# A change to a kernel

A Trainium2 kernel in Tile for eight cores. Each change is traced through the code before it is run; then its result is given, and at the end why.

## The inputs

From the reference program:

~~~python
kernel_name = 'mk_prb_d1_jaxref_r4_e6b66f'
~~~

The reference program's inputs, by name, type and shape, before any split over the cores:

~~~text
L0_attn_x: bfloat16 [1, 4096, 512]
L0_attn_W_attn: bfloat16 [1536, 512]
L0_attn_W_proj: bfloat16 [512, 512]
L0_attn_w_std: bfloat16 [16]
L0_attn_w_rec: bfloat16 [16]
L0_ffn_gate_w: bfloat16 [512, 1536]
L0_ffn_up_w: bfloat16 [512, 1536]
L0_ffn_down_w: bfloat16 [1536, 512]
L0_ffn_gate_scale: bfloat16 [1536]
L0_ffn_up_scale: bfloat16 [1536]
L0_ffn_down_scale: bfloat16 [512]
~~~

## The kernel

This version passes the check below.

~~~python
import concourse.tile as tile
import concourse.bass as bass
from concourse import mybir
from concourse.masks import make_identity
from concourse.kernels.custom_comms.mesh import tile_mesh_allgather_device, tile_mesh_alltoall_device
FP = mybir.dt.float32
BF = mybir.dt.bfloat16
U16 = mybir.dt.uint16
U32 = mybir.dt.uint32
BUD = 1.0
SHIFT = 60.0
LIM = 27.0
LO, HI = 1e-36, 1e30
ALU = mybir.AluOpType
AF = mybir.ActivationFunctionType
RG = [list(range(8))]
def input_shard_spec():
    ax = ("core_a", "core_b", "hbm")
    return {
        "L0_attn_w_std": (ax,),
        "L0_attn_w_rec": (ax,),
        "L0_ffn_gate_w": (("core_a", "core_b"), "hbm"),
        "L0_ffn_up_w": (("core_a", "core_b"), "hbm"),
        "L0_ffn_down_w": (("core_a", "core_b"), "hbm"),
    }
def kernel(tc, ins, outs):
    nc = tc.nc
    P = 128
    F = 256
    x2 = ins["L0_attn_x"][0]
    Wa = ins["L0_attn_W_attn"]
    Wp = ins["L0_attn_W_proj"]
    out2 = outs[0][0]
    pid = nc.partition_id()
    NCH, NS = 8, 4
    SC = 1.0 / (32.0 ** 0.5)
    ET = mybir.EngineType
    xrv = x2.rearrange("(s r p) c -> p s r c", p=P, r=8)
    with tc.sbuf_pool(name="const", bufs=1) as cp, \
         tc.sbuf_pool(name="work", bufs=3) as wp, \
         tc.sbuf_pool(name="pp", bufs=7) as ppool, \
         tc.psum_pool(name="psc", bufs=3) as psc, \
         tc.psum_pool(name="pso", bufs=1) as pso, \
         tc.psum_pool(name="psm", bufs=1) as psm, \
         tc.manual_schedule(engines={ET.PE, ET.Activation, ET.DVE, ET.Pool, ET.SP}):
        xres = cp.tile([P, NS, 512], BF, name="xres")
        def load_own(s):
            nc.sync.dma_start(out=xres[:, s, :], in_=xrv[:, s, bass.ds(pid, 1), :].rearrange("p o c -> p (o c)"))
        load_own(0)
        ident = cp.tile([P, P], BF, name="ident")
        make_identity(nc, ident[:])
        epst = cp.tile([P, 1], FP, name="epst")
        nc.gpsimd.memset(epst[:], 1e-5)
        dmy = cp.tile([P, 1], FP, name="dmy")
        nc.scalar.activation(dmy[:], epst[:], AF.Sqrt)
        hm = cp.tile([P, 2], FP, name="hm")
        nc.gpsimd.memset(hm[:, 1:2], 0.0)
        for i, lo in enumerate((24, 48, 72, 96, 104, 112, 120)):
            nc.gpsimd.affine_select(out=hm[:, 1:2], in_=hm[:, 1:2], pattern=[[0, 1]], compare_op=ALU.is_gt, fill=float(1 - i % 2), base=lo, channel_multiplier=-1)
        nc.gpsimd.tensor_scalar(hm[:, 0:1], hm[:, 1:2], -1.0, 1.0, op0=ALU.mult, op1=ALU.add)
        wraw = cp.tile([P, 512], BF, name="wraw")
        wsw = cp.tile([P, 512], BF, name="wsw")
        wvraw = cp.tile([64, 512], BF, name="wvraw")
        wsb = cp.tile([P, 2, 2], BF, name="wsb")
        wsr = cp.tile([P, 2], FP, name="wsr")
        for s in range(1, NS):
            load_own(s)
        nc.sync.dma_start(out=wraw[0:48, :], in_=Wa[bass.ds(pid * 48, 48), :])
        nc.sync.dma_start(out=wraw[48:96, :], in_=Wa[bass.ds(pid * 48 + 384, 48), :])
        nc.sync.dma_start(out=wsb[:, 0, :], in_=ins["L0_attn_w_std"][:].partition_broadcast(P))
        nc.sync.dma_start(out=wsb[:, 1, :], in_=ins["L0_attn_w_rec"][:].partition_broadcast(P))
        nc.sync.dma_start(out=wraw[96:112, :], in_=Wa[bass.ds(pid * 16 + 1280, 16), :])
        nc.sync.dma_start(out=wraw[112:128, :], in_=Wa[bass.ds(pid * 16 + 1408, 16), :])
        nc.sync.dma_start(out=wsw[112:128, :], in_=Wa[bass.ds(pid * 16 + 1280, 16), :])
        nc.sync.dma_start(out=wsw[96:112, :], in_=Wa[bass.ds(pid * 16 + 1408, 16), :])
        nc.sync.dma_start(out=wvraw[:, :], in_=Wa[bass.ds(pid * 64 + 768, 64), :])
        fraw = cp.tile([P, 3, 768], BF, name="fraw")
        nc.sync.dma_start(out=fraw[:, 0, :], in_=ins["L0_ffn_gate_w"][:])
        nc.sync.dma_start(out=fraw[:, 1, :], in_=ins["L0_ffn_up_w"][:])
        nc.sync.dma_start(out=fraw[:, 2, :].rearrange("p (k i) -> p k i", k=3), in_=ins["L0_ffn_down_w"][:].rearrange("(k p) i -> p k i", p=P))
        mask = cp.tile([P, P], BF, name="mask")
        nc.gpsimd.memset(mask[:], 1.0)
        nc.gpsimd.affine_select(out=mask[:], in_=mask[:], pattern=[[1, P]], compare_op=ALU.is_ge, fill=0.0, base=0, channel_multiplier=-1)
        shiftt = cp.tile([P, 1], FP, name="shiftt")
        nc.gpsimd.memset(shiftt[:], -SHIFT)
        wpr = cp.tile([P, 4, 512], BF, name="wpr")
        nc.sync.dma_start(out=wpr[:], in_=Wp[:].rearrange("(k p) c -> p k c", p=P))
        gsr = cp.tile([P, 2, 12], BF, name="gsr")
        nc.sync.dma_start(out=gsr[:, 0, :], in_=ins["L0_ffn_gate_scale"][:].rearrange("(b p) -> p b", p=P))
        nc.sync.dma_start(out=gsr[:, 1, :], in_=ins["L0_ffn_up_scale"][:].rearrange("(b p) -> p b", p=P))
        dsb = cp.tile([P, 512], BF, name="dsb")
        nc.sync.dma_start(out=dsb[:], in_=ins["L0_ffn_down_scale"][:].partition_broadcast(P))
        def mslot():
            return psm.tile([P, 512], FP, name="m", tag="m")[:]
        def mslot_bf(n):
            return mslot().bitcast(BF).rearrange("p (k t) -> p k t", k=4)[:, :, 0:n]
        own = cp.tile([P, NS, 4, P], BF, name="own")
        xA = cp.tile([P, 8, 512], BF, name="xA")
        xB = cp.tile([P, 8, 3 * 512], BF, name="xB")
        def xcols(j, k):
            s, r0 = j // 2, 4 * (j % 2)
            if s == 0:
                return xA[:, r0:r0 + 4, k * P:(k + 1) * P]
            o = (s - 1) * 512 + k * P
            return xB[:, r0:r0 + 4, o:o + P]
        QT = [cp.tile([P, 512], BF, name=f"QT{j}") for j in range(NCH)]
        KT = [cp.tile([P, 256], BF, name=f"KT{j}") for j in range(NCH)]
        Vx = [cp.tile([P, 4, 2, 33], BF, name=f"Vx{j}") for j in range(NCH)]
        for j in range(NCH):
            nc.gpsimd.memset(Vx[j][:, :, :, 32:33], 1.0)
        aall = cp.tile([P, 8, 3, 64], BF, name="aall")
        alast = {}
        wT = cp.tile([P, 4, 2, 2, 32], BF, name="wT")
        wvT = cp.tile([P, 4, 64], BF, name="wvT")
        wpT = cp.tile([P, 4, 512], BF, name="wpT")
        def ln_own(ss):
            m = len(ss)
            stats = wp.tile([P, 4, 6], FP, name="stats")
            mv = wp.tile([P, 4, 2], FP, name="mv")
            std = wp.tile([P, 4], FP, name="std")
            rstd = wp.tile([P, 4], FP, name="rstd")
            nmr = wp.tile([P, 4], FP, name="nmr")
            for i, s in enumerate(ss):
                nc.vector.bn_stats(out=stats[:, i, :], in_=xres[:, s, :])
            for i, s in enumerate(ss):
                nc.vector.bn_aggr(out=mv[:, i, :], in_=stats[:, i, :])
            nc.scalar.activation(std[:, 0:m], mv[:, 0:m, 1], AF.Sqrt, bias=epst[:])
            if m > 1:
                scale_w1()
            nc.vector.reciprocal(rstd[:, 0:m], std[:, 0:m])
            nc.vector.scalar_tensor_tensor(nmr[:, 0:m], mv[:, 0:m, 0], -1.0, rstd[:, 0:m], op0=ALU.mult, op1=ALU.mult)
            xns = []
            for i, s in enumerate(ss):
                xn = wp.tile([P, 512], BF, name="xn", bufs=4)
                nc.vector.tensor_scalar(xn[:], xres[:, s, :], rstd[:, i:i + 1], nmr[:, i:i + 1], op0=ALU.mult, op1=ALU.add)
                xns.append(xn)
            for i, s in enumerate(ss):
                pt = mslot_bf(P) if i == 0 else ring()[0].bitcast(BF).rearrange("p (k t) -> p k t", k=4)[:, :, 0:P]
                for k in range(4):
                    nc.tensor.transpose(pt[:, k, :], xns[i][:, k * P:(k + 1) * P], ident[:])
                if i % 2 == 0:
                    nc.vector.tensor_copy(own[:, s], pt)
                else:
                    nc.scalar.copy(own[:, s], pt)
        rowc = cp.tile([P, 2], FP, name="rowc")
        def scale_w1():
            um = cp.tile([P, 2], FP, name="um")
            wcl = cp.tile([P, 2], FP, name="wcl")
            nc.vector.tensor_scalar(wsr[:], wsb[:, :, 0], hm[:, 0:1], None, op0=ALU.mult)
            nc.vector.scalar_tensor_tensor(wsr[:], wsb[:, :, 1], hm[:, 1:2], wsr[:], op0=ALU.mult, op1=ALU.add)
            nc.vector.tensor_scalar(wcl[:], wsr[:], 1e-8, None, op0=ALU.max)
            nc.scalar.activation(rowc[:], wcl[:], AF.Sqrt)
            nc.scalar.activation(dmy[:], epst[:], AF.Exp)
            scale_w.um = um
        def scale_w():
            um = scale_w.um
            nc.vector.tensor_scalar(um[96:128, 0:1], wsr[96:128, 1:2], 0.1, None, op0=ALU.is_le)
            nc.vector.tensor_scalar(um[96:128, 1:2], wsr[96:128, 1:2], 0.1, None, op0=ALU.is_gt)
            nc.vector.tensor_tensor(rowc[96:128, :], rowc[96:128, :], um[96:128, :], op=ALU.mult)
            nc.vector.tensor_scalar(wraw[:], wraw[:], rowc[:, 0:1], None, op0=ALU.mult)
            nc.vector.scalar_tensor_tensor(wraw[96:128, :], wsw[96:128, :], rowc[96:128, 1:2], wraw[96:128, :], op0=ALU.mult, op1=ALU.add)
        def ring(n=1):
            t = psc.tile([P, 2, 512], FP, name="ps")
            return t[:, 0, :], t[:, 1, :]
        def prep_w():
            b0, b1 = ring()
            ptw = b0.bitcast(BF).rearrange("p (k t) -> p k t", k=4)[:, :, 0:P]
            ptv = b1.bitcast(BF).rearrange("p (k t) -> p k t", k=4)[:, :, 0:64]
            for k in range(4):
                nc.tensor.transpose(ptv[:, k, :], wvraw[:, k * P:(k + 1) * P], ident[0:64, 0:64])
            for k in range(4):
                nc.tensor.transpose(ptw[:, k, :], wraw[:, k * P:(k + 1) * P], ident[:])
            wTv = wT[:].rearrange("p k q h d -> p k (q h) d")
            nc.scalar.copy(wTv[:, :, :, 0:24], ptw[:, :, 0:96].rearrange("p k (q d) -> p k q d", q=4))
            nc.scalar.copy(wTv[:, :, :, 24:32], ptw[:, :, 96:128].rearrange("p k (q d) -> p k q d", q=4))
            nc.scalar.copy(wvT[:], ptv)
        EARLY = 3
        def prep_qk(j):
            if j < EARLY:
                pq, pvs[j] = ring()
            else:
                pq = mslot()
            for k in range(4):
                nc.tensor.matmul(pq.rearrange("p (r t) -> p r t", r=4), lhsT=wT[:, k].rearrange("p a b c -> p (a b c)"), rhs=xcols(j, k), start=(k == 0), stop=(k == 3))
            pk = pq[64:128, :].rearrange("p (a b t) -> p a b t", a=2, b=2)
            for par in range(2):
                nc.vector.tensor_scalar(KT[j][64 * par:64 * par + 64, :].rearrange("p (a t) -> p a t", a=2), pk[:, :, par, :], LIM, -LIM, op0=ALU.min, op1=ALU.max)
            nc.vector.tensor_scalar(QT[j][0:64, :], pq[0:64, :], LIM, -LIM, op0=ALU.min, op1=ALU.max)
            nc.vector.tensor_copy(QT[j][64:128, :], QT[j][0:64, :])
            yield 1.05
        pvs = {}
        def prep_v(j):
            pv = (pvs[j] if j < EARLY else mslot())[:, 0:F].rearrange("p (i d) -> p i d", i=4)
            for i in range(4):
                for k in range(4):
                    nc.tensor.matmul(pv[:, i, :], lhsT=xcols(j, k)[:, i, :], rhs=wvT[:, k, :], start=(k == 0), stop=(k == 3))
            nc.vector.tensor_copy(Vx[j][:, :, :, 0:32], pv.rearrange("p i (h d) -> p i h d", h=2))
            yield 0.55
        fe = wp.tile([P, 3 * 768], BF, name="fe", tag="yall", bufs=1)
        fall_ = cp.tile([P, 8, 3 * 768], BF, name="fall")
        fall = fall_[:]
        def quant():
            fr = fraw[:].rearrange("p a b -> p (a b)")
            nc.vector.tensor_scalar(fe[:].bitcast(U16), fr.bitcast(U16), 0x7F80, None, op0=ALU.bitwise_and)
            nc.vector.tensor_scalar(fe[:], fe[:], 2.0 ** -6, 24.0, op0=ALU.max, op1=ALU.mult)
            nc.vector.tensor_tensor(fr, fr, fe[:], op=ALU.add)
            nc.vector.tensor_tensor(fr, fr, fe[:], op=ALU.subtract)
            return fr
        base = [cp.tile([P, 512], FP, name=f"base{s}") for s in range(NS)]
        hT = cp.tile([P, 12, 512], BF, name="hT")
        def ffn():
            gsf = cp.tile([P, 12], FP, name="gsf")
            usf = cp.tile([P, 12], FP, name="usf")
            nc.vector.tensor_copy(gsf[:], gsr[:, 0, :])
            nc.vector.tensor_scalar(usf[:], gsr[:, 1, :], 0.5, None, op0=ALU.mult)
            def wblk(which, k, b):
                a = which * 768 + (b % 6) * P
                return fall[:, 2 * k + b // 6, a:a + P]
            def up(g, w):
                for b in range(2 * g, 2 * g + 2):
                    pu = mslot()
                    for k in range(4):
                        nc.tensor.matmul(pu.rearrange("p (s t) -> p s t", s=4), lhsT=wblk(1, k, b), rhs=own[:, :, k, :], start=(k == 0), stop=(k == 3))
                    nc.vector.scalar_tensor_tensor(hT[:, b, :], pu, usf[:, b:b + 1], w[:, b % 2, :], op0=ALU.mult, op1=ALU.mult)
                    yield 1.05
            prev = None
            for g in range(6):
                gb = wp.tile([P, 2, 512], BF, name="gb", bufs=2)
                th = wp.tile([P, 2, 512], BF, name="th", bufs=2)
                for b in range(2 * g, 2 * g + 2):
                    pg = mslot()
                    for k in range(4):
                        nc.tensor.matmul(pg.rearrange("p (s t) -> p s t", s=4), lhsT=wblk(0, k, b), rhs=own[:, :, k, :], start=(k == 0), stop=(k == 3))
                    nc.vector.tensor_scalar(gb[:, b % 2, :], pg, gsf[:, b:b + 1], None, op0=ALU.mult)
                    yield 1.05
                nc.scalar.activation(th[:], gb[:], AF.Tanh, scale=0.5)
                nc.vector.scalar_tensor_tensor(th[:], th[:], 1.0, gb[:], op0=ALU.add, op1=ALU.mult)
                if prev is not None:
                    yield from up(*prev)
                prev = (g, th)
            yield from up(*prev)
            for s in range(NS):
                pd = mslot()
                for b in range(12):
                    nc.tensor.matmul(pd.rearrange("p (r f) -> p r f", r=2), lhsT=hT[:, b, s * P:(s + 1) * P], rhs=fall[:, 2 * (b // 3):2 * (b // 3) + 2, 1536 + (b % 3) * F:1536 + (b % 3) * F + F], start=(b == 0), stop=(b == 11))
                    if b % 4 == 3 and b < 11:
                        yield 1.05
                nc.vector.tensor_tensor(base[s][:], pd, dsb[:], op=ALU.mult)
                nc.vector.tensor_tensor(base[s][:] if s < 3 else ysrc[:, 3, :], base[s][:], xres[:, s, :], op=ALU.add)
                yield 1.05
        def prep_proj():
            for o in range(2):
                pt = mslot_bf(256)
                for o2 in range(2):
                    for k in range(4):
                        nc.tensor.transpose(pt[:, k, o2 * P:(o2 + 1) * P], wpr[:, 2 * o + o2, k * P:(k + 1) * P], ident[:])
                nc.vector.tensor_copy(wpT[:, :, o * F:(o + 1) * F], pt)
                yield 0.55
        ar = cp.tile([P, 8, 192], BF, name="ar")
        ysrc = cp.tile([P, 4, 512], BF, name="ysrc")
        def exchange():
            tile_mesh_alltoall_device(tc, ar[:], aall[:].rearrange("p r s d -> p r (s d)"), replica_groups=RG)
        def project_tile(src, add_ap, dst, big):
            og = wp.tile([P, 512], BF, name="og", bufs=2)
            nc.vector.tensor_copy(og[:].rearrange("p (r d) -> p r d", r=8), src)
            b0, b1 = ring() if big else (mslot(), None)
            pt = b0.bitcast(BF).rearrange("p (k t) -> p k t", k=4)[:, :, 0:P]
            for k in range(4):
                nc.tensor.transpose(pt[:, k, :], og[:, k * P:(k + 1) * P], ident[:])
            aT = wp.tile([P, 4, P], BF, name="aT", bufs=2)
            if big:
                nc.scalar.copy(aT[:], pt)
            else:
                nc.vector.tensor_copy(aT[:], pt)
            yield 0.3
            pj = b1 if big else mslot()
            for k in range(4):
                nc.tensor.matmul(pj, lhsT=aT[:, k, :], rhs=wpT[:, k, :], start=(k == 0), stop=(k == 3))
                if k == 1 and not big:
                    yield 0.53
            nc.vector.tensor_tensor(dst, pj, add_ap, op=ALU.add)
            yield 0.53
        def finish():
            arv = ar[:].rearrange("p r (s d) -> p r s d", s=3)
            for s in range(3):
                yield from project_tile(arv[:, :, s, :], base[s][:], ysrc[:, s, :], False)
            dst = fall[:, :, 0:2048]
            tile_mesh_allgather_device(tc, dst, ysrc[:].rearrange("p s c -> p (s c)"), "R p f -> S p R f", replica_groups=RG)
            for s in range(3):
                nc.sync.dma_start(out=out2[1024 * s:1024 * (s + 1), :].rearrange("(r p) c -> p r c", p=P), in_=fall[:, :, 512 * s:512 * (s + 1)])
        rlall = cp.tile([P, 32, 2], FP, name="rlall")
        qm = cp.tile([P, 16], FP, name="qm")
        good0 = cp.tile([P, 1], FP, name="good0")
        nc.gpsimd.memset(qm[:], 0.0)
        def in_window(out, rl, tmp):
            nc.vector.tensor_scalar(tmp, rl, HI, None, op0=ALU.is_lt)
            nc.vector.scalar_tensor_tensor(out, rl, LO, tmp, op0=ALU.is_gt, op1=ALU.mult)
        def check_qk():
            for j in range(NCH):
                nc.vector.tensor_reduce(qm[0:64, j:j + 1], QT[j][0:64, :], axis=mybir.AxisListType.X, op=ALU.max, apply_absolute_value=True)
                nc.vector.tensor_reduce(qm[:, 8 + j:9 + j], KT[j][:], axis=mybir.AxisListType.X, op=ALU.max, apply_absolute_value=True)
                yield 0.3
        def check_rows():
            n = 60
            ta = cp.tile([P, 60], FP, name="ta")
            tb = cp.tile([P, 60], FP, name="tb")
            in_window(ta[:], rlall[:, 0:30].rearrange("p q h -> p (q h)"), tb[:])
            nc.vector.tensor_scalar(tb[:, 0:16], qm[:], LIM, None, op0=ALU.is_lt)
            nc.vector.tensor_tensor(ta[:, 0:16], ta[:, 0:16], tb[:, 0:16], op=ALU.mult)
            nc.vector.tensor_reduce(good0[:], ta[:], axis=mybir.AxisListType.X, op=ALU.min)
            yield 0.1
        def flag(oc):
            w = 128
            ta = cp.tile([P, 8, 4], FP, name="fa")
            tb = cp.tile([P, 8, 4], FP, name="fb")
            g = cp.tile([P, 1], FP, name="fg")
            ones = cp.tile([P, 1], FP, name="ones")
            fi = cp.tile([1, 1], mybir.dt.int32, name="fi")
            nc.gpsimd.memset(ones[:], 1.0)
            in_window(ta[:], oc[:, :, w:w + 4], tb[:])
            nc.vector.tensor_tensor(ta[:], ta[:], oc[:, :, w + 4:w + 8], op=ALU.mult)
            nc.vector.tensor_reduce(g[:], ta[:].rearrange("p a b -> p (a b)"), axis=mybir.AxisListType.X, op=ALU.min)
            pf = mslot()[0:1, 0:1]
            nc.tensor.matmul(pf, lhsT=g[:], rhs=ones[:], start=True, stop=True)
            nc.vector.tensor_scalar(fi[:], pf, 127.5, None, op0=ALU.is_lt)
            return nc.values_load(fi[0:1, 0:1], min_val=0, max_val=1)
        def fallback():
            for j in range(NCH):
                pq = ring()[0]
                for k in range(4):
                    nc.tensor.matmul(pq.rearrange("p (r t) -> p r t", r=4), lhsT=wT[:, k].rearrange("p a b c -> p (a b c)"), rhs=xcols(j, k), start=(k == 0), stop=(k == 3))
                pk = pq[64:128, :].rearrange("p (a b t) -> p a b t", a=2, b=2)
                for par in range(2):
                    nc.vector.tensor_copy(KT[j][64 * par:64 * par + 64, :].rearrange("p (a t) -> p a t", a=2), pk[:, :, par, :])
                nc.vector.tensor_copy(QT[j][0:64, :], pq[0:64, :])
                nc.vector.tensor_copy(QT[j][64:128, :], QT[j][0:64, :])
            neg = cp.tile([P, P], FP, name="neg")
            nc.gpsimd.memset(neg[:], 0.0)
            nc.gpsimd.affine_select(out=neg[:], in_=neg[:], pattern=[[-1, P]], compare_op=ALU.is_ge, fill=-1e30, base=0, channel_multiplier=1)
            af = cp.tile([P, 8, 4, 64], BF, name="af")
            mx = cp.tile([P, 8], FP, name="mx")
            nm = cp.tile([P, 1], FP, name="nm")
            rf = cp.tile([P, 1], FP, name="rf")
            for qt in range(32):
                ntile = qt // 8 + 1
                def stile(h, g):
                    ps = psc.tile([P, 2, 512], FP, name="ps")
                    kts = [[kt for kt in range(8 * g + par, min(8 * g + 8, qt + 1), 2)] for par in range(2)]
                    for par in range(2):
                        r = 64 * par + 32 * h
                        for kt in kts[par]:
                            c = (kt - 8 * g) // 2 * P
                            nc.tensor.matmul(ps[:, par, c:c + P], lhsT=QT[qt // 4][r:r + 32, (qt % 4) * P:(qt % 4 + 1) * P], rhs=KT[kt // 4][r:r + 32, (kt % 4) // 2 * P:(kt % 4) // 2 * P + P], start=True, stop=True, skip_group_check=True)
                            if kt == qt:
                                nc.vector.tensor_tensor(ps[:, par, c:c + P], ps[:, par, c:c + P], neg[:], op=ALU.add)
                    return ps, kts
                for h in range(2):
                    n = 0
                    for g in range(ntile):
                        ps, kts = stile(h, g)
                        for par in range(2):
                            if kts[par]:
                                nc.vector.tensor_reduce(mx[:, n:n + 1], ps[:, par, 0:P * len(kts[par])], axis=mybir.AxisListType.X, op=ALU.max)
                                n += 1
                    nc.vector.tensor_reduce(nm[:], mx[:, 0:n], axis=mybir.AxisListType.X, op=ALU.max)
                    nc.vector.tensor_scalar(nm[:], nm[:], -SC, None, op0=ALU.mult)
                    po = pso.tile([P, 4, 2, 33], FP, name="po")[:, 0, 0, :]
                    for g in range(ntile):
                        ps, kts = stile(h, g)
                        p = ppool.tile([P, 2, 512], BF, name="pt")
                        pt = mslot().bitcast(BF).rearrange("p (a t) -> p a t", t=P)
                        order = []
                        for par in range(2):
                            if kts[par]:
                                w = P * len(kts[par])
                                nc.scalar.activation(p[:, par, 0:w], ps[:, par, 0:w], AF.Exp, scale=SC, bias=nm[:])
                                order += [(kt, par, i * P) for i, kt in enumerate(kts[par])]
                        for a, (kt, par, c) in enumerate(order):
                            nc.tensor.transpose(pt[:, a, :], p[:, par, c:c + P], ident[:])
                        pT = ppool.tile([P, 2, 512], BF, name="pt")[:].rearrange("p a (b t) -> p (a b) t", t=P)
                        nc.vector.tensor_copy(pT[:, 0:len(order), :], pt[:, 0:len(order), :])
                        for a, (kt, par, c) in enumerate(order):
                            nc.tensor.matmul(po, lhsT=pT[:, a, :], rhs=Vx[kt // 4][:, kt % 4, h, :], start=(g == 0 and a == 0), stop=(g == ntile - 1 and a == len(order) - 1))
                    nc.vector.reciprocal(rf[:], po[:, 32:33])
                    nc.vector.tensor_scalar(af[:, qt % 8, qt // 8, 32 * h:32 * h + 32], po[:, 0:32], rf[:], None, op0=ALU.mult)
            arf = cp.tile([P, 8, 4, 64], BF, name="arf")
            tile_mesh_alltoall_device(tc, arf[:].rearrange("p r s d -> p r (s d)"), af[:].rearrange("p r s d -> p r (s d)"), replica_groups=RG)
            for s in range(NS):
                for _ in project_tile(arf[:, :, s, :], base[s][:] if s < 3 else ysrc[:, 3, :], ysrc[:, s, :], False):
                    pass
            tile_mesh_allgather_device(tc, fall[:, :, 0:2048], ysrc[:].rearrange("p s c -> p (s c)"), "R p f -> S p R f", replica_groups=RG)
            for s in range(NS):
                nc.sync.dma_start(out=out2[1024 * s:1024 * (s + 1), :].rearrange("(r p) c -> p r c", p=P), in_=fall[:, :, 512 * s:512 * (s + 1)])
        def gather_o(b):
            q0, nq = blocks[b]
            w = nq // P * 64 + (8 if b == 8 else 0)
            oc = cp.tile([P, 8, w], BF, name=f"oc{b}")
            tile_mesh_allgather_device(tc, oc[:], alast[b][:], "R p f -> S p R f", replica_groups=RG)
            return oc
        def project(b, oc, big):
            q0, nq = blocks[b]
            ocv = oc[:, :, 0:nq // P * 64].rearrange("p r (q d) -> p q r d", d=64)
            gens = []
            for i in range(nq // P):
                t = q0 // P + i
                yo = wp.tile([P, 512], BF, name="yo", bufs=4)
                def one(i=i, t=t, yo=yo):
                    yield from project_tile(ocv[:, i], fall[:, t - 24, 1536:2048], yo[:], big)
                    nc.sync.dma_start(out=out2[P * t:P * (t + 1), :], in_=yo[:])
                gens.append(one())
            if big:
                for _ in range(3):
                    for g in gens:
                        next(g, None)
                yield 0.0
            else:
                for g in gens:
                    yield from g
        blocks = [(512 * j, 512) for j in range(7)] + [(3584, 256), (3840, 256)]
        bursts = []
        for b, (q0, nq) in enumerate(blocks):
            nkt = (q0 + nq) // P
            step = 2 if nq == 512 else 4
            for k0 in range(0, nkt, step):
                tiles = []
                for par in range(2):
                    ents = []
                    for kt in range(k0 + par, min(k0 + step, nkt), 2):
                        off = max(kt * P - q0, 0)
                        ents.append((kt, len(ents) * nq, off, nq - off))
                    tiles.append(ents)
                bursts.append((b, k0 == 0, k0 + step >= nkt, tiles))
        pss, pts, pos = {}, {}, {}
        def scores(i):
            b, _, _, tiles = bursts[i]
            q0, nq = blocks[b]
            j, qo = q0 // 512, q0 % 512
            pss[i] = [psc.tile([P, 2, 512], FP, name="ps") for _ in range(2)]
            nent = max(len(t) for t in tiles)
            for e in range(nent):
                for par in range(2):
                    if e >= len(tiles[par]):
                        continue
                    kt, c, off, n = tiles[par][e]
                    kc = ((kt % 4) // 2) * P
                    for h in range(2):
                        r = 64 * par + 32 * h
                        nc.tensor.matmul(pss[i][par][:, h, c:c + n], lhsT=KT[kt // 4][r:r + 32, kc:kc + P], rhs=QT[j][r:r + 32, qo + off:qo + nq], start=True, stop=True, skip_group_check=True)
        def exps(i):
            b, _, _, tiles = bursts[i]
            q0, nq = blocks[b]
            pts[i] = []
            for par in range(2):
                p = ppool.tile([P, 2, 512], BF, name="pt")
                kt, c, off, n = tiles[par][-1]
                w = c + n
                nc.scalar.activation(p[:, :, 0:w], pss[i][par][:, :, 0:w], AF.Exp, scale=SC, bias=shiftt[:])
                for kt, c, off, n in tiles[par]:
                    if kt * P >= q0:
                        nc.vector.tensor_tensor(p[:, :, c:c + P], p[:, :, c:c + P], mask[:].rearrange("p (o f) -> p o f", o=1).broadcast_to([P, 2, P]), op=ALU.mult)
                pts[i].append(p)
        def av(i):
            b, first, last, tiles = bursts[i]
            q0, nq = blocks[b]
            nb4 = nq // P
            if first:
                pos[b] = pso.tile([P, 4, 2, 33], FP, name="po")
            po = pos[b]
            for par in range(2):
                for kt, c, off, n in tiles[par]:
                    for qb in range(off // P, nb4):
                        for h in range(2):
                            a = c + qb * P - off
                            nc.tensor.matmul(po[:, qb, h, :], lhsT=pts[i][par][:, h, a:a + P], rhs=Vx[kt // 4][:, kt % 4, h, :], start=(first and par == 0 and kt == 0 and qb == 0 and h == 0), stop=(kt == q0 // P + qb), skip_group_check=True)
            if last:
                rl = rlall[:, q0 // P:q0 // P + nb4].rearrange("p q (h o) -> p q h o", o=1)
                nc.vector.reciprocal(rl, po[:, 0:nb4, :, 32:33])
                if q0 < 3072:
                    j = q0 // 512
                    dst = aall[:, 4 * (j % 2):4 * (j % 2) + 4, j // 2, :]
                else:
                    w = nb4 * 64
                    alast[b] = cp.tile([P, w + 8 if b == 8 else w], BF, name=f"al{b}")
                    if b == 8:
                        nc.vector.tensor_copy(alast[b][:, w:w + 4], rlall[:, 30:32].rearrange("p q h -> p (q h)"))
                        nc.vector.tensor_copy(alast[b][:, w + 4:w + 8], good0[:].broadcast_to([P, 4]))
                    dst = alast[b][:, 0:w].rearrange("p (q d) -> p q d", d=64)
                nc.vector.tensor_tensor(dst.rearrange("p q (h d) -> p q h d", h=2), po[:, 0:nb4, :, 0:32], rl.broadcast_to([P, nb4, 2, 32]), op=ALU.mult)
        from collections import deque
        queue = deque()
        done = set()
        now = [0]
        def run(budget=None, until=None, force=False, only=None):
            t = 0.0
            while queue:
                if until is not None and until in done:
                    return t
                if budget is not None and t >= budget:
                    return t
                idx = next((i for i, q in enumerate(queue) if (only is None or q[0] == only) and (force or q[2] <= now[0])), None)
                if idx is None:
                    return t
                name, g, _ = queue[idx]
                try:
                    t += next(g)
                except StopIteration:
                    done.add(name)
                    del queue[idx]
            return t
        def add(name, g, ready=0):
            queue.append((name, g, ready))
        lnq = {}
        with tc.collective(replica_groups=RG, shared_outs=[xA[:], xB[:], fall], sems=3) as cc:
            ln_own([0])
            inc = cc.remote_dma_broadcast_einops(xA[:], own[:, 0].rearrange("p k t -> p (k t)"), remote_sem=cc.sems[0], repeat="R p f -> S p R f")
            cc.wait_inc(cc.sems[0], inc, acquire=[xA[:]])
            ln_own([1, 2, 3])
            inc = cc.remote_dma_broadcast_einops(xB[:], own[:, 1:4].rearrange("p s k t -> p (s k t)"), remote_sem=cc.sems[1], repeat="R p f -> S p R f")
            cc.wait_inc(cc.sems[1], inc, acquire=[xB[:]])
            scale_w()
            prep_w()
            fr = quant()
            inc = cc.remote_dma_broadcast_einops(fall, fr, remote_sem=cc.sems[2], repeat="R p f -> S p R f")
            cc.wait_inc(cc.sems[2], inc, acquire=[fall])
        for j in range(NCH):
            add(("qk", j), prep_qk(j))
            add(("v", j), prep_v(j))
            if j == 3:
                add("proj", prep_proj())
        add("ffn", ffn())
        add("cqk", check_qk())
        run(until=("qk", 0))
        scores(0)
        run(until=("qk", 1), only=("qk", 1))
        credit = 0.0
        nb = len(bursts)
        ocl = []
        def after(i):
            b, _, last, _ = bursts[i]
            if not last:
                return
            if b == 5:
                exchange()
                add("fin", finish(), now[0] + 6)
            elif b >= 6:
                oc = gather_o(b)
                add(("pj", b), project(b, oc, b == 8), now[0] + (7 if b == 6 else 4))
                if b == 7:
                    run(until="cqk")
                    add("crow", check_rows())
                    run(until="crow", only="crow")
                if b == 8:
                    ocl.append(oc)
        for i in range(nb):
            now[0] = i
            exps(i)
            if i + 1 < nb:
                if bursts[i + 1][1]:
                    run(until=("qk", blocks[bursts[i + 1][0]][0] // 512))
                scores(i + 1)
            last = i >= nb - 1
            if not last:
                credit += BUD
                credit -= run(budget=min(credit, 0.1))
            if i > 0:
                if bursts[i - 1][2]:
                    run(until=("v", blocks[bursts[i - 1][0]][0] // 512))
                av(i - 1)
                after(i - 1)
            if not last:
                credit = min(credit - run(budget=min(credit, 0.1)), 1.0)
        av(nb - 1)
        after(nb - 1)
        run(force=True)
        bad = flag(ocl[0])
        with tc.If(bad > 0):
            fallback()
~~~

## The check

Each version is built for the chip and then run in the instruction-level simulator with its race detector on. The run must end, and the outputs must be finite and agree with the reference within bounds. A version can fail by a data race, a semaphore race, a deadlock, NaN or inf, wrong values, a read of memory that it has not written, or a refusal by the build. The simulator fills memory that was never written with NaN and refuses most reads of bytes that still belong to an earlier tile. Tile gives a tile its slot at its first write; tiles of one tag take their slots in the order in which the code first writes them, while other ready work may be reordered; a deadlock over slots is found when the kernel is built. The race detector takes semaphore waits and drains, with what follows from them, as order. Queue order serves between TensorE's matmuls and transposes, except in the row-tile case below; on another engine it does not order a compute instruction's write after an earlier compute instruction's read, whatever the distance. It also counts as data races, when nothing orders them, two engines on one PSUM bank and 32-partition quadrant, reads included; two matmuls from different row tiles of one tiling mode into one bank and quadrant; and two Pool instructions in which different Q7 cores both read or both write the same 16 partitions, the cores being counted from each operand's start partition. A wait on an engine's compute instruction covers its earlier compute instructions. Most reads of SBUF or PSUM bytes last written under another tensor's name are refused, padding included.

## Change 1, to the kernel above

~~~diff
--- before.py
+++ after.py
@@ -63,6 +63,8 @@
         wvraw = cp.tile([64, 512], BF, name="wvraw")
         wsb = cp.tile([P, 2, 2], BF, name="wsb")
         wsr = cp.tile([P, 2], FP, name="wsr")
+        fraw = cp.tile([P, 3, 768], BF, name="fraw")
+        nc.sync.dma_start(out=fraw[:, 0, :], in_=ins["L0_ffn_gate_w"][:])
         for s in range(1, NS):
             load_own(s)
         nc.sync.dma_start(out=wraw[0:48, :], in_=Wa[bass.ds(pid * 48, 48), :])
@@ -74,8 +76,6 @@
         nc.sync.dma_start(out=wsw[112:128, :], in_=Wa[bass.ds(pid * 16 + 1280, 16), :])
         nc.sync.dma_start(out=wsw[96:112, :], in_=Wa[bass.ds(pid * 16 + 1408, 16), :])
         nc.sync.dma_start(out=wvraw[:, :], in_=Wa[bass.ds(pid * 64 + 768, 64), :])
-        fraw = cp.tile([P, 3, 768], BF, name="fraw")
-        nc.sync.dma_start(out=fraw[:, 0, :], in_=ins["L0_ffn_gate_w"][:])
         nc.sync.dma_start(out=fraw[:, 1, :], in_=ins["L0_ffn_up_w"][:])
         nc.sync.dma_start(out=fraw[:, 2, :].rearrange("p (k i) -> p k i", k=3), in_=ins["L0_ffn_down_w"][:].rearrange("(k p) i -> p k i", p=P))
         mask = cp.tile([P, P], BF, name="mask")
@@ -196,34 +196,27 @@
                     nc.tensor.matmul(pv[:, i, :], lhsT=xcols(j, k)[:, i, :], rhs=wvT[:, k, :], start=(k == 0), stop=(k == 3))
             nc.vector.tensor_copy(Vx[j][:, :, :, 0:32], pv.rearrange("p i (h d) -> p i h d", h=2))
             yield 0.55
-        fe = wp.tile([P, 3 * 768], BF, name="fe", tag="yall", bufs=1)
         fall_ = cp.tile([P, 8, 3 * 768], BF, name="fall")
         fall = fall_[:]
-        def quant():
-            fr = fraw[:].rearrange("p a b -> p (a b)")
-            nc.vector.tensor_scalar(fe[:].bitcast(U16), fr.bitcast(U16), 0x7F80, None, op0=ALU.bitwise_and)
-            nc.vector.tensor_scalar(fe[:], fe[:], 2.0 ** -6, 24.0, op0=ALU.max, op1=ALU.mult)
-            nc.vector.tensor_tensor(fr, fr, fe[:], op=ALU.add)
-            nc.vector.tensor_tensor(fr, fr, fe[:], op=ALU.subtract)
+        fe = wp.tile([P, 1536], BF, name="fe", tag="fe", bufs=1)
+        def quant(lo, n):
+            fr = fraw[:].rearrange("p a b -> p (a b)")[:, lo:lo + n]
+            f = fe[:, 0:n]
+            nc.gpsimd.tensor_scalar(f.bitcast(U16), fr.bitcast(U16), 0x7F80, None, op0=ALU.bitwise_and)
+            nc.gpsimd.tensor_scalar(f, f, 2.0 ** -6, 24.0, op0=ALU.max, op1=ALU.mult)
+            nc.gpsimd.tensor_tensor(fr, fr, f, op=ALU.add)
+            nc.gpsimd.tensor_tensor(fr, fr, f, op=ALU.subtract)
             return fr
         base = [cp.tile([P, 512], FP, name=f"base{s}") for s in range(NS)]
         hT = cp.tile([P, 12, 512], BF, name="hT")
-        def ffn():
-            gsf = cp.tile([P, 12], FP, name="gsf")
-            usf = cp.tile([P, 12], FP, name="usf")
+        def wblk(which, k, b):
+            a = which * 768 + (b % 6) * P
+            return fall[:, 2 * k + b // 6, a:a + P]
+        gsf = cp.tile([P, 12], FP, name="gsf")
+        usf = cp.tile([P, 12], FP, name="usf")
+        def gate():
             nc.vector.tensor_copy(gsf[:], gsr[:, 0, :])
             nc.vector.tensor_scalar(usf[:], gsr[:, 1, :], 0.5, None, op0=ALU.mult)
-            def wblk(which, k, b):
-                a = which * 768 + (b % 6) * P
-                return fall[:, 2 * k + b // 6, a:a + P]
-            def up(g, w):
-                for b in range(2 * g, 2 * g + 2):
-                    pu = mslot()
-                    for k in range(4):
-                        nc.tensor.matmul(pu.rearrange("p (s t) -> p s t", s=4), lhsT=wblk(1, k, b), rhs=own[:, :, k, :], start=(k == 0), stop=(k == 3))
-                    nc.vector.scalar_tensor_tensor(hT[:, b, :], pu, usf[:, b:b + 1], w[:, b % 2, :], op0=ALU.mult, op1=ALU.mult)
-                    yield 1.05
-            prev = None
             for g in range(6):
                 gb = wp.tile([P, 2, 512], BF, name="gb", bufs=2)
                 th = wp.tile([P, 2, 512], BF, name="th", bufs=2)
@@ -234,11 +227,14 @@
                     nc.vector.tensor_scalar(gb[:, b % 2, :], pg, gsf[:, b:b + 1], None, op0=ALU.mult)
                     yield 1.05
                 nc.scalar.activation(th[:], gb[:], AF.Tanh, scale=0.5)
-                nc.vector.scalar_tensor_tensor(th[:], th[:], 1.0, gb[:], op0=ALU.add, op1=ALU.mult)
-                if prev is not None:
-                    yield from up(*prev)
-                prev = (g, th)
-            yield from up(*prev)
+                nc.vector.scalar_tensor_tensor(hT[:, 2 * g:2 * g + 2, :], th[:], 1.0, gb[:], op0=ALU.add, op1=ALU.mult)
+        def ffn():
+            for b in range(12):
+                pu = mslot()
+                for k in range(4):
+                    nc.tensor.matmul(pu.rearrange("p (s t) -> p s t", s=4), lhsT=wblk(1, k, b), rhs=own[:, :, k, :], start=(k == 0), stop=(k == 3))
+                nc.vector.scalar_tensor_tensor(hT[:, b, :], pu, usf[:, b:b + 1], hT[:, b, :], op0=ALU.mult, op1=ALU.mult)
+                yield 1.05
             for s in range(NS):
                 pd = mslot()
                 for b in range(12):
@@ -260,30 +256,40 @@
         ysrc = cp.tile([P, 4, 512], BF, name="ysrc")
         def exchange():
             tile_mesh_alltoall_device(tc, ar[:], aall[:].rearrange("p r s d -> p r (s d)"), replica_groups=RG)
-        def project_tile(src, add_ap, dst, big):
-            og = wp.tile([P, 512], BF, name="og", bufs=2)
-            nc.vector.tensor_copy(og[:].rearrange("p (r d) -> p r d", r=8), src)
-            b0, b1 = ring() if big else (mslot(), None)
-            pt = b0.bitcast(BF).rearrange("p (k t) -> p k t", k=4)[:, :, 0:P]
-            for k in range(4):
-                nc.tensor.transpose(pt[:, k, :], og[:, k * P:(k + 1) * P], ident[:])
-            aT = wp.tile([P, 4, P], BF, name="aT", bufs=2)
-            if big:
-                nc.scalar.copy(aT[:], pt)
-            else:
-                nc.vector.tensor_copy(aT[:], pt)
-            yield 0.3
-            pj = b1 if big else mslot()
-            for k in range(4):
-                nc.tensor.matmul(pj, lhsT=aT[:, k, :], rhs=wpT[:, k, :], start=(k == 0), stop=(k == 3))
-                if k == 1 and not big:
+        def project_tiles(srcs, adds, dsts, big, post=None):
+            n = len(srcs)
+            ogs = []
+            for src in srcs:
+                og = wp.tile([P, 512], BF, name="og", bufs=4)
+                nc.vector.tensor_copy(og[:].rearrange("p (r d) -> p r d", r=8), src)
+                ogs.append(og)
+            yield 0.1
+            for a in range(0, n, 2):
+                m = min(2, n - a)
+                bk = ring() if big else (mslot(), None)
+                pt = bk[0].bitcast(BF).rearrange("p (i k t) -> p i k t", i=2, k=4)
+                for i in range(m):
+                    for k in range(4):
+                        nc.tensor.transpose(pt[:, i, k, :], ogs[a + i][:, k * P:(k + 1) * P], ident[:])
+                aT = wp.tile([P, 2, 4, P], BF, name="aT", bufs=2)
+                if big:
+                    nc.scalar.copy(aT[:, 0:m], pt[:, 0:m])
+                else:
+                    nc.vector.tensor_copy(aT[:, 0:m], pt[:, 0:m])
+                yield 0.55
+                for i in range(m):
+                    pj = ring()[0] if big else mslot()
+                    for k in range(4):
+                        nc.tensor.matmul(pj, lhsT=aT[:, i, k, :], rhs=wpT[:, k, :], start=(k == 0), stop=(k == 3))
+                        if k == 1 and not big:
+                            yield 0.53
+                    nc.vector.tensor_tensor(dsts[a + i], pj, adds[a + i], op=ALU.add)
+                    if post:
+                        post(a + i)
                     yield 0.53
-            nc.vector.tensor_tensor(dst, pj, add_ap, op=ALU.add)
-            yield 0.53
         def finish():
             arv = ar[:].rearrange("p r (s d) -> p r s d", s=3)
-            for s in range(3):
-                yield from project_tile(arv[:, :, s, :], base[s][:], ysrc[:, s, :], False)
+            yield from project_tiles([arv[:, :, s, :] for s in range(3)], [base[s][:] for s in range(3)], [ysrc[:, s, :] for s in range(3)], False)
             dst = fall[:, :, 0:2048]
             tile_mesh_allgather_device(tc, dst, ysrc[:].rearrange("p s c -> p (s c)"), "R p f -> S p R f", replica_groups=RG)
             for s in range(3):
@@ -323,7 +329,7 @@
             pf = mslot()[0:1, 0:1]
             nc.tensor.matmul(pf, lhsT=g[:], rhs=ones[:], start=True, stop=True)
             nc.vector.tensor_scalar(fi[:], pf, 127.5, None, op0=ALU.is_lt)
-            return nc.values_load(fi[0:1, 0:1], min_val=0, max_val=1)
+            return lambda: nc.values_load(fi[0:1, 0:1], min_val=0, max_val=1)
         def fallback():
             for j in range(NCH):
                 pq = ring()[0]
@@ -385,9 +391,8 @@
                     nc.vector.tensor_scalar(af[:, qt % 8, qt // 8, 32 * h:32 * h + 32], po[:, 0:32], rf[:], None, op0=ALU.mult)
             arf = cp.tile([P, 8, 4, 64], BF, name="arf")
             tile_mesh_alltoall_device(tc, arf[:].rearrange("p r s d -> p r (s d)"), af[:].rearrange("p r s d -> p r (s d)"), replica_groups=RG)
-            for s in range(NS):
-                for _ in project_tile(arf[:, :, s, :], base[s][:] if s < 3 else ysrc[:, 3, :], ysrc[:, s, :], False):
-                    pass
+            for _ in project_tiles([arf[:, :, s, :] for s in range(NS)], [base[s][:] if s < 3 else ysrc[:, 3, :] for s in range(NS)], [ysrc[:, s, :] for s in range(NS)], False):
+                pass
             tile_mesh_allgather_device(tc, fall[:, :, 0:2048], ysrc[:].rearrange("p s c -> p (s c)"), "R p f -> S p R f", replica_groups=RG)
             for s in range(NS):
                 nc.sync.dma_start(out=out2[1024 * s:1024 * (s + 1), :].rearrange("(r p) c -> p r c", p=P), in_=fall[:, :, 512 * s:512 * (s + 1)])
@@ -400,22 +405,11 @@
         def project(b, oc, big):
             q0, nq = blocks[b]
             ocv = oc[:, :, 0:nq // P * 64].rearrange("p r (q d) -> p q r d", d=64)
-            gens = []
-            for i in range(nq // P):
-                t = q0 // P + i
-                yo = wp.tile([P, 512], BF, name="yo", bufs=4)
-                def one(i=i, t=t, yo=yo):
-                    yield from project_tile(ocv[:, i], fall[:, t - 24, 1536:2048], yo[:], big)
-                    nc.sync.dma_start(out=out2[P * t:P * (t + 1), :], in_=yo[:])
-                gens.append(one())
-            if big:
-                for _ in range(3):
-                    for g in gens:
-                        next(g, None)
-                yield 0.0
-            else:
-                for g in gens:
-                    yield from g
+            t0, nt = q0 // P, nq // P
+            yos = [wp.tile([P, 512], BF, name="yo", bufs=4) for _ in range(nt)]
+            def store(i):
+                nc.sync.dma_start(out=out2[P * (t0 + i):P * (t0 + i + 1), :], in_=yos[i][:])
+            yield from project_tiles([ocv[:, i] for i in range(nt)], [fall[:, t0 + i - 24, 1536:2048] for i in range(nt)], [y[:] for y in yos], big, store)
         blocks = [(512 * j, 512) for j in range(7)] + [(3584, 256), (3840, 256)]
         bursts = []
         for b, (q0, nq) in enumerate(blocks):
@@ -490,6 +484,14 @@
         queue = deque()
         done = set()
         now = [0]
+        aux = deque([["gate", gate()]])
+        def run_aux():
+            while aux:
+                try:
+                    return next(aux[0][1])
+                except StopIteration:
+                    aux.popleft()
+            return None
         def run(budget=None, until=None, force=False, only=None):
             t = 0.0
             while queue:
@@ -510,24 +512,31 @@
         def add(name, g, ready=0):
             queue.append((name, g, ready))
         lnq = {}
-        with tc.collective(replica_groups=RG, shared_outs=[xA[:], xB[:], fall], sems=3) as cc:
+        with tc.collective(replica_groups=RG, shared_outs=[xA[:], xB[:], fall], sems=4) as cc:
             ln_own([0])
             inc = cc.remote_dma_broadcast_einops(xA[:], own[:, 0].rearrange("p k t -> p (k t)"), remote_sem=cc.sems[0], repeat="R p f -> S p R f")
             cc.wait_inc(cc.sems[0], inc, acquire=[xA[:]])
+            fr = quant(0, 768)
+            inc = cc.remote_dma_broadcast_einops(fall[:, :, 0:768], fr, remote_sem=cc.sems[3], repeat="R p f -> S p R f")
+            cc.wait_inc(cc.sems[3], inc, acquire=[fall[:, :, 0:768]])
             ln_own([1, 2, 3])
             inc = cc.remote_dma_broadcast_einops(xB[:], own[:, 1:4].rearrange("p s k t -> p (s k t)"), remote_sem=cc.sems[1], repeat="R p f -> S p R f")
             cc.wait_inc(cc.sems[1], inc, acquire=[xB[:]])
             scale_w()
             prep_w()
-            fr = quant()
-            inc = cc.remote_dma_broadcast_einops(fall, fr, remote_sem=cc.sems[2], repeat="R p f -> S p R f")
-            cc.wait_inc(cc.sems[2], inc, acquire=[fall])
+            fr = quant(768, 1536)
+            inc = cc.remote_dma_broadcast_einops(fall[:, :, 768:2304], fr, remote_sem=cc.sems[2], repeat="R p f -> S p R f")
+            cc.wait_inc(cc.sems[2], inc, acquire=[fall[:, :, 768:2304]])
         for j in range(NCH):
             add(("qk", j), prep_qk(j))
             add(("v", j), prep_v(j))
             if j == 3:
                 add("proj", prep_proj())
-        add("ffn", ffn())
+        def up_down():
+            while run_aux() is not None:
+                yield 1.05
+            yield from ffn()
+        add("ffn", up_down())
         add("cqk", check_qk())
         run(until=("qk", 0))
         scores(0)
@@ -568,10 +577,15 @@
                 av(i - 1)
                 after(i - 1)
             if not last:
-                credit = min(credit - run(budget=min(credit, 0.1)), 1.0)
+                t = run_aux() if i >= 1 and credit > -1.0 else None
+                if t is None:
+                    t = run(budget=min(credit, 0.1))
+                credit = min(credit - t, 1.0)
         av(nb - 1)
         after(nb - 1)
+        run(force=True, only=("pj", 7))
+        bad = flag(ocl[0])
         run(force=True)
-        bad = flag(ocl[0])
+        bad = bad()
         with tc.If(bad > 0):
             fallback()
~~~

### Trace

1. Hunks, in order.
- `fraw` and its gate load move ahead of the later `load_own` calls.
- `fe` shrinks to 1536 columns under tag "fe". `quant(lo, n)` moves from DVE to Pool.
- `ffn` splits into `gate()` (matmuls, tanh, write `hT`) and `ffn()` (up in place on `hT`, then down). `gsf`, `usf` and `wblk` move out.
- `project_tile` becomes `project_tiles`: "og" bufs 4, aT `[P,2,4,P]`, two tiles per transpose bank. `finish`, `fallback` and `project` follow it.
- `flag` returns a lambda.
- `aux`, `run_aux` and `up_down` are new, and the second half of each trip calls `run_aux` first.
- `sems=4`, with two broadcasts into column ranges of `fall`.
- At the end come `run(force=True, only=("pj", 7))`, `flag`, and the rest of the queue.

2. Data of the two broadcasts. `quant(0, 768)` touches `fraw[:,0,:]`, loaded by the moved DMA; `quant(768, 1536)` touches rows 1 and 2. They land in `fall[:, :, 0:768]` and `fall[:, :, 768:2304]`, which are disjoint and together cover 2304. `wblk(0,..)` ends at 5*128+128 = 768. `wblk(1,..)` covers 768 to 1536, and down covers 1536 to 2304. `sems[3]` and `sems[2]` each have one broadcast and one wait, so no wait can be met by another's increment. Each core sends before it waits, in the same order on all eight, so no cycle forms.

3. Pool operands. `fe` and `fraw` are in SBUF, so the ban on PSUM is kept. Every instruction starts at partition 0, so core k always has partitions 16k to 16k+15. The chain `f` → `f` → `fr` → `fr` is read after write, and the second call's write of `fe` follows the first call's reads; Tile orders these by access. The sums round to bf16 on output as before. Question: is `bitwise_and` on a U16 view legal on Pool? The Trainium skill describes raw-bit mode for the Vector engine only and does not say either way for Pool. This stays open as a build or value risk.

4. Does the gate starve the queue so that some `Vx[j]` is read unwritten? Credits by hand:
- Trip 0: 1.0, v0 takes 0.55, v1 takes 0.55, leaving -0.10.
- Trip 1: 0.90, qk2 takes 1.05, leaving -0.15; gate leaves -1.20.
- Trip 2: -0.20, the first `run` has a negative budget and does nothing; gate leaves -1.25.
- Trip 12: -0.70 before the twelfth gate step, -1.75 after.
- Trip 13: -0.75; gate ends with its last tanh and `hT` write.

The queue therefore gets only forced work in trips 2 to 13. Block 2 is bursts 6 to 11, and burst 10 reads kt 8 and 9, which is `Vx[2]`. `av(10)` is in trip 11. That trip first sees `bursts[12][1]` true and calls `run(until=("qk", 3))`, whose FIFO order runs v2 and then qk3. `Vx[2]` is written before `av(10)`. For each later 512-block the trip of its last burst forces qk of the next, and so its own v first. Blocks 7 and 8 use `Vx[7]` in their last burst only, under `run(until=("v", ...))`. The starvation is harmless to data.

5. qk2's ring tile now stays live from trip 1 until v2 in trip 11, because `pvs[2]` is its second bank. "ps" has three slots. Does `scores` block? Each trip emits `exps(i)`, which releases both score tiles, before `scores(i+1)` needs two; two slots remain. v2's matmuls write an existing tile, so they need no new slot. qk3 uses `mslot()`. No cycle.

6. The single "m" slot. qk, v, proj, gate and up each finish reading their bank before yielding. `pd` and the small `pj` stay open across yields. Gate has ended by trip 13, before `ffn()` starts, and `up_down` drains `aux` in any case. fin and pj follow ffn in FIFO order. The risk is the out-of-order `only=("pj", 7)` and the early `flag`: could fin or pj6 hold an open `pj` there?

7. Late trips. There are 72 bursts (2+4+6+8+10+12+14+8+8). fin is added in trip 42 and ready at 48; pj6 is added in 56, ready at 63; pj7 is added in 64, ready at 68. From trip 14 the remaining queue work is about 36 units less forced steps, so ffn and cqk end near trip 51, and fin's nine steps end near 56. Credit idles at 1.0 until trip 63.
- Trip 63: pj6 steps 0.10, 0.55.
- Trips 64 to 67: two steps each, through step 10.
- Trip 68: step 11; then pj6 stops and pj7 takes 0.10.
- Trip 69: 0.55, 0.53. Trip 70: 0.53, 0.53, with pj7's second `pj` open.
- Trip 71 does no queue work.

The `only` run then emits pj7's last step, closing its own bank. Only pj8 remains, so `flag`'s `mslot()` finds no open tile. `fall[:, ..., 1536:2048]` was gathered by fin before pj6 and pj7, so pj7 does not read down weights.

8. `project_tiles` shapes. `i=2, k=4, t=128` of bf16 is 2048 bytes, exactly one bank. Four "og" are live at most, within bufs=4. "yo" has 4 slots and pj6 writes four, each released by its store. For `big`, `ring()[0]` is used for `pj`, and the unwritten second banks are never read.

9. `hT[:, 2g:2g+2, :]` is written as (tanh+1)*gb for all twelve blocks before any up reads it. `usf` and `gsf` are written at the first gate step. The up operation reads one PSUM input and one SBUF input, which is legal on DVE.

10. SBUF in bytes. Large const tiles come to about 162,064, work 27,648, pp 14,336 and small tiles about 2,480: 206,528 against about 212,800. The margin is about 6 KiB. Growth is og +2048, aT +2048, fe -1536.

11. `flag` reads `oc[:, :, 128:136]` of the block-8 gather, which is emitted before it. `values_load` runs later on an `fi` that nothing rewrites. The `If` stays last.

12. Weighing. No cycle, unwritten read or unordered access was found. The riskiest new access is the early read of `Vx[2]` under the gate's starvation, closed by `run(until=("qk", ...))` ahead of `av`. The out-of-order pj7 is closed by the FIFO, which has fin and pj6 finished. What remains is the U16 `bitwise_and` on Pool, which nothing printed refuses; if it fails, refusal by the build is likeliest. The forecast is a pass, with moderate confidence.

Verdict before the run: it passes the check (chance of passing: 62 in 100).

### Result

The version was refused by the build.

~~~text
AssertionError: tensor_scalar on nc.gpsimd: op0=bitwise_and and op1=bypass must each be one of bypass, add, subtract, mult, max, min, is_equal, is_gt, is_ge, is_le, is_lt, the Pool engine's TENSOR_SCALAR op set (neuron-cc: NCC_IXCG966 "Instruction engine check failed (Pool)"; a bit-vector op pair is a Vector-engine-only form there, NCC_IBIR766). not_equal and the bit-vector ops run on nc.vector.tensor_scalar; divide, pow, mod and abs_max on neither engine's tensor_scalar
~~~

## Trying a fix

Step 3 left this open. The message refuses `op0=bitwise_and` with `op1=bypass` in `tensor_scalar on nc.gpsimd`, which is the mask line of `quant`. It sends bit-vector ops to `nc.vector.tensor_scalar`; the `max`/`mult` pair is in the Pool set, so only the mask line must change engine.

~~~diff
--- before.py
+++ after.py
@@ -203,5 +203,5 @@
             fr = fraw[:].rearrange("p a b -> p (a b)")[:, lo:lo + n]
             f = fe[:, 0:n]
-            nc.gpsimd.tensor_scalar(f.bitcast(U16), fr.bitcast(U16), 0x7F80, None, op0=ALU.bitwise_and)
+            nc.vector.tensor_scalar(f.bitcast(U16), fr.bitcast(U16), 0x7F80, None, op0=ALU.bitwise_and)
             nc.gpsimd.tensor_scalar(f, f, 2.0 ** -6, 24.0, op0=ALU.max, op1=ALU.mult)
             nc.gpsimd.tensor_tensor(fr, fr, f, op=ALU.add)
~~~

The mask returns to the engine on which the passing kernel ran it, and both calls of `quant` share the line. The new DVE to Pool dependence, and the second mask's wait for the first call's Pool reads of `fe`, point backward in the code, so no cycle forms. No space is added. The remaining risk is a fault the early refusal hid: the sliced broadcasts, the margin of about 6 KiB, or a slot cycle over "ps" or "m". Chance of passing: 75 in 100.

The patched version passed the check.

The run confirms that the masking line was the build's only objection and that the version as a whole passes the check; it was not run on a chip. No run tested a hunk alone. The patch cures the fault and keeps the change, except that the mask of both `quant` calls is Vector-engine work again, with a wait before Pool's `max`/`mult` line. Returning all of `quant` to `nc.vector` would give up more.

## Why change 1 failed

The build's message gives the deciding rule: a Pool `tensor_scalar` takes only ops from a short arithmetic and comparison set, and bit-vector ops belong to the Vector engine. The Trainium skill's page on DVE scalar operands describes raw-bit mode for that engine, which agrees. Before the change the mask was safe because all of `quant` stood on `nc.vector`.

On a chip. The build refuses this version, so no program exists and nothing reaches a chip.

The trace in hindsight. Step 3 reached the right line and asked the right question: "is `bitwise_and` on a U16 view legal on Pool?" Step 12 then forecast a pass because "nothing printed refuses" it, though it named a build refusal as the likeliest failure. The diff showed an engine swap of an op whose raw-bit mode the Trainium skill describes for the Vector engine, so the open point deserved to weigh more in the verdict.

Step 4 is right about `Vx[2]`: the forced run in trip 5 only exhausts qk2, whose instructions were emitted in trip 1, and v2 and qk3 are forced in trip 11, ahead of `av(10)`. Its remark on blocks 7 and 8 is wrong for block 8: `av(nb - 1)` stands after the loop with no `run` directly in front of it. `Vx[7]` is still written by then, because block 7's last burst calls `run(until=("v", 7))` in trip 64 at the latest.

Step 2 settles the columns and semaphores of the two broadcasts, and that holds. The slot and credit steps concern a program that this version never became; the patched version, with the same schedule code, passed.

To carry over. When a change moves a `tensor_scalar` from `nc.vector` to `nc.gpsimd`, check both of its ops against the set that Pool's `tensor_scalar` accepts; a bit-vector op such as `bitwise_and` is not in it and stays on `nc.vector`.
